# A change to a kernel

A Trainium2 kernel in raw Bass. Each change is traced through the code before it is run; then its result is given, and at the end why.

## The inputs

From the reference program:

~~~python
kernel_name = 'mk_xattn_ffn_d2_seqx_r4_6aefb0'
~~~

The reference program's inputs, by name, type and shape:

~~~text
x: float32 [8, 112, 256]
ctx_1024: float32 [8, 375, 256]
mask_SxS2_fk0: float32 [112, 375]
L0_xattn_w_q: float32 [256, 256]
L0_xattn_b_q: float32 [256]
L0_xattn_w_kv: float32 [256, 512]
L0_xattn_b_kv: float32 [512]
L0_xattn_w_out: float32 [256, 256]
L0_xattn_b_out: float32 [256]
L0_ffn_centroids: float32 [8, 256]
L0_ffn_Wp: float32 [256, 256]
L0_ffn_bp: float32 [256]
L0_ffn_W1: float32 [8, 256, 1024]
L0_ffn_b1: float32 [8, 1024]
L0_ffn_W2: float32 [8, 1024, 256]
L0_ffn_b2: float32 [8, 256]
L1_xattn_Wq: float32 [256, 256]
L1_xattn_Wkv: float32 [512, 256]
L1_xattn_Wout: float32 [256, 256]
L1_ffn_w1: float32 [1024, 256]
L1_ffn_conv_w: float32 [1024, 1, 3]
L1_ffn_conv_b: float32 [1024]
L1_ffn_w2: float32 [256, 1024]
~~~

## The kernel

This version passes the check below. Parts that the changes do not touch are left out, as marked.

~~~python
import concourse.bass as bass
from concourse import mybir
from contextlib import ExitStack
F32 = mybir.dt.float32
F32R = mybir.dt.float32r
BF16 = mybir.dt.bfloat16
I32 = mybir.dt.int32
U32 = mybir.dt.uint32
ALU = mybir.AluOpType
ACT = mybir.ActivationFunctionType
AX = mybir.AxisListType
B, S, D = 8, 112, 256
# ... lines 13 to 16 left out
T = B * S
DC = D // 128
HALF = T // 2
E, F = 8, 1024
FC = F // 128
LN_EPS = 1e-5
NR = 2.0 ** 23 * 1.5
GROUPS = 4
NT = (2 * T + E * 127) // 128
def product3(nc, out, w, x, first=True, last=True):
    ins = None
    for k, ((wh, wl), (xh, xl)) in enumerate(zip(w, x)):
        for n, (a, b) in enumerate(((wh, xh), (wh, xl), (wl, xh))):
            ins = nc.tensor.matmul(out, a, b, start=first and k == 0 and n == 0,
                                   stop=last and k == len(w) - 1 and n == 2)
    return ins
def xattn_ffn_kernel(nc, x, ctx, mask, w_q0, b_q0, w_kv0, b_kv0, w_out0, b_out0, centroids, w_p, b_p,
# ... lines 34 to 38 left out
    def pb(name, shape=(128, 512), dt=F32):
        return scope[-1].enter_context(nc.psum_tensor(name, list(shape), dt))
    phase_sems = []
    def sem(name):
        phase_sems.append(nc.alloc_semaphore(name))
        return phase_sems[-1]
# ... lines 45 to 52 left out
    with main:
        x_sb = sb("x_sb", [S, B, D])
        ident = sb("ident", [128, 128])
        ones = sb("ones", [128, 128])
        xn = sb("xn", [S, B, D])
        wu_t = sb("wu_t", [128, DC, F], F32R)
        wd_t = sb("wd_t", [128, FC, D], BF16)
# ... lines 60 to 66 left out
        with setup:
            id_zero = sem("id_zero")
            id_done = sem("id_done")
            with nc.Block() as block:
                @block.gpsimd
                def _(pool):
                    nc.gpsimd.memset(ident[:], 0.0).then_inc(id_zero, 1)
                    nc.gpsimd.memset(ones[:], 1.0).then_inc(id_zero, 1)
# ... lines 75 to 78 left out
        def chain(name):
            s = sem(name)
            n = [0]
            def bind(eng):
                def link(ins):
                    n[0] += 1
                    ins.then_inc(s, 1)
                    eng.wait_ge(s, n[0])
                return link
            return bind
        def attention_layer(tag, scale, sources, transposed, x_from, bias_q, bias_kv, bias_out, mask):
            st = ExitStack()
            scope.append(st)
            with st:
# ... lines 93 to 120 left out
                xnt = sb(f"{tag}_xnt", [128, 2, DC, HALF], F32R)
                qp = sb(f"{tag}_qp", [128, 2, DC, HALF], F32R)
# ... lines 123 to 131 left out
                s = pb(f"{tag}_s", (128, 2048))
                ring = [pb(f"{tag}_ring{i}") for i in range(4)]
# ... lines 134 to 200 left out
                def columns(b):
                    return slice(b * S, (b + 1) * S)
# ... lines 203 to 206 left out
                with nc.Block() as block:
                    @block.sync
                    def _(sp):
# ... lines 210 to 220 left out
                        def load_x(half):
                            bs = slice(4 * half, 4 * half + 4)
                            sp.dma_start(x_sb[:, bs], x_from.rearrange("b s d -> s b d")[:, bs]).then_inc(x_in[half], 16)
# ... lines 224 to 254 left out
                    def _(pool):
# ... lines 256 to 280 left out
                        def biased(b):
                            wait_read(pool, "bo")
                            pool.wait_ge(xn_out, 4 if b < 4 else 8)
                            g_.tensor_tensor(x_sb[:, b], x_sb[:, b], bo_all[:], ALU.add).then_inc(x_biased, 1)
# ... lines 285 to 326 left out
                    def _(act):
# ... lines 328 to 367 left out
                        def normal(half, c):
# ... lines 369 to 371 left out
                            a.activation(xnt[:, 0, c], bank("xt", half, c)[:, 0:HALF], ACT.Copy).then_inc(xt_hi, 1)
                        def queries(half, m):
                            wait_filled(act, "q", half, m)
                            src = bank("q", half, m)[:, 0:HALF]
# ... lines 376 to 382 left out
                        def odd_heads(half, m):
                            act.wait_ge(side_out, 1)
                            cols = slice(half * HALF, (half + 1) * HALF)
# ... lines 386 to 418 left out
                        a.activation(tick[:, 2:3], ones[0:1, 0:1], ACT.Exp)
# ... lines 420 to 478 left out
                    def _(dve):
                        v = nc.vector
                        def moments(half):
# ... lines 482 to 484 left out
                            for b in bs:
                                v.bn_stats(stats[:, b], x_sb[:, b]).then_inc(stats_out, 1)
# ... lines 487 to 489 left out
                        def normal(half):
                            dve.wait_ge(rstd_out, half + 1)
                            for b in range(4 * half, 4 * half + 4):
                                v.tensor_scalar(xn[:, b], x_sb[:, b], mv[:, b, 0:1], rstd[:, b:b + 1], ALU.subtract,
                                                ALU.mult).then_inc(xn_out, 1)
                        def weight(n, which):
# ... lines 496 to 499 left out
                            if which < 2:
                                for e in range(2):
                                    ins = v.tensor_tensor(by_row_group(lo, e), head_sorted(src, e),
                                                          by_row_group(hi, e).bitcast(F32), ALU.subtract)
                            else:
                                ins = v.tensor_tensor(lo, src, hi.bitcast(F32), ALU.subtract)
                            ins.then_inc(is_read("wt", which) if transposed else w_lo, 1)
# ... lines 507 to 510 left out
                        def first_keys(m):
                            dve.wait_ge(k_first, m + 1)
                            src, hi, lo = bank("k", 0, m)[:, 0:SKP], kp[:, 0, 0, m].bitcast(F32), kp[:, 0, 1, m]
                            if mask is None:
                                ins = v.scalar_tensor_tensor(lo, src, b_col[:, DC + m:DC + m + 1], hi, ALU.add, ALU.subtract)
                            else:
                                ins = v.tensor_tensor(lo, src, hi, ALU.subtract)
                            ins.then_inc(is_read("k", 0, m), 1)
                        def turned_x(half, c):
                            dve.wait_ge(xt_hi, DC * half + c + 1)
                            v.tensor_tensor(xnt[:, 1, c], bank("xt", half, c)[:, 0:HALF], xnt[:, 0, c].bitcast(F32),
                                            ALU.subtract).then_inc(is_read("xt", half, c), 1)
                        def queries(half, m):
                            dve.wait_ge(q_hi, DC * half + m + 1)
                            src, hi, lo = bank("q", half, m)[:, 0:HALF], qp[:, 0, m].bitcast(F32), qp[:, 1, m]
                            if mask is None:
                                ins = v.scalar_tensor_tensor(lo, src, b_col[:, m:m + 1], hi, ALU.add, ALU.subtract)
                            else:
                                ins = v.tensor_tensor(lo, src, hi, ALU.subtract)
                            ins.then_inc(is_read("q", half, m), 1)
                        def even_heads(half, m):
                            cols = slice(half * HALF, (half + 1) * HALF)
# ... lines 533 to 537 left out
                        def maxima(t, i):
                            dve.wait_ge(s_filled, t + 1)
                            pair = slice(2 * i, 2 * i + 2)
                            if mask is None:
                                v.reduce_max(mx[:, t % 2, pair], s[0:S].rearrange("p (r n) -> p r n", r=4)[:, pair, 0:SK],
                                             AX.X).then_inc(max_raw, 1)
                            else:
                                if t >= 2:
                                    wait_filled(dve, "et", t - 2, 2)
                                for r in (2 * i, 2 * i + 1):
                                    v.memset(tick[:, r % 2:r % 2 + 1], 0.0)
                                    ins = v.tensor_tensor_reduce(
                                        out=es[:, t % 2, r, 0:SK], in0=s[0:S, r * 512:r * 512 + SK], in1=mask_sb[:], scale=1.0,
                                        scalar=-3.0e38, op0=ALU.add, op1=ALU.max, accum_out=mx[:, t % 2, r:r + 1])
                                ins.then_inc(max_raw, 1)
                            dve.wait_ge(max_raw, 2 * t + i + 1)
                            v.tensor_scalar(shift[:, t % 2, pair], mx[:, t % 2, pair], -scale, None, ALU.mult)\
# ... lines 555 to 569 left out
                        def add(b):
                            wait_filled(dve, "y", b)
                            if mask is None:
                                dve.wait_ge(x_biased, b + 1)
                            v.tensor_tensor(x_sb[:, b, :], x_sb[:, b, :], bank("y", b)[0:S, 0:D], ALU.add)\
                                .then_inc(is_read("y", b), 1)
# ... lines 576 to 641 left out
                    def _(pe):
# ... lines 643 to 657 left out
                        def biases():
                            pe.wait_ge(row_out, 2)
                            wait_free(pe, "bias")
                            for i in range(2 * DC):
                                nc.tensor.matmul(bank("bias")[:, 2 * i:2 * i + 2], b_turned[0:1, i * 128:(i + 1) * 128],
                                                 ones[0:1, 0:2], start=True, stop=True)
                            for c in range(DC):
                                last = nc.tensor.matmul(bank("bias")[:, 64 + c * S:64 + (c + 1) * S],
                                                        b_row[0:1, 2 * D + c * 128:2 * D + (c + 1) * 128], ones[0:1, 0:S],
# ... lines 667 to 708 left out
                        def turned_x(half, c):
                            pe.wait_ge(xn_out, 4 * half + 4)
                            wait_free(pe, "xt", half, c)
                            for i in range(4):
                                last = nc.tensor.transpose(bank("xt", half, c)[:, i * S:(i + 1) * S],
                                                           xn[:, 4 * half + i, c * 128:(c + 1) * 128], ident[0:S, 0:S])
                            last.then_inc(is_filled("xt", half, c), 1)
                        def queries(half, m):
# ... lines 717 to 720 left out
                            product(bank("q", half, m)[:, 0:HALF], [(wr[:, 0, 0, k, ms], wr[:, 1, 0, k, ms]) for k in range(DC)],
                                    [(xnt[:, 0, k], xnt[:, 1, k]) for k in range(DC)]).then_inc(is_filled("q", half, m), 1)
                        def scores(t):
# ... lines 724 to 733 left out
                            for n, (i, j) in enumerate(((0, 0), (0, 1), (1, 0))):
                                for r in range(4):
                                    rows = slice(32 * r, 32 * r + 32)
                                    last = nc.tensor.matmul(s[0:S, r * 512:r * 512 + SKP], qz[rows, e, i, c, columns(b)],
# ... lines 738 to 844 left out
        def experts_phase():
            st = ExitStack()
            scope.append(st)
            with st:
# ... lines 849 to 925 left out
                hb = [pb(f"ex_h{i}", (128, 1024)) for i in range(2)]
                yb = [pb(f"ex_y{i}") for i in range(2)]
                tb = [pb(f"ex_t{i}") for i in range(2)]
# ... lines 929 to 987 left out
                with nc.Block() as block:
# ... lines 989 to 1079 left out
                    def _(act):
                        a = nc.scalar
                        a.activation(cen_sq, cen[:], ACT.Square, accum_out=cen_s[:, 0:1]).then_inc(cen_ss, 1)
                        a.activation(tick[:], ones[0:1, 0:1], ACT.Gelu)
# ... lines 1084 to 1108 left out
                        for half in range(2):
# ... lines 1110 to 1114 left out
                            act.dma_start(xn_rows.rearrange("(b s) d -> s b d", s=S)[:, bs], xn[:, bs]).then_inc(xn_kept, 16)
# ... lines 1116 to 1133 left out
                        for n in range(4):
                            act.wait_ge(wt_ps, n + 1)
                            dst = wu_t[:, n] if n < 2 else wd_t[:, 4 * (n - 2):4 * (n - 1)].rearrange("p c d -> p (c d)")
                            a.activation(dst, hb[n % 2][:], ACT.Copy).then_inc(wt_out, 1)
                    @block.vector
                    def _(dve):
                        link = link_dve(dve)
                        v = nc.vector
                        for b in range(B + 2):
                            if b < B:
                                v.bn_stats(stats[:, b], x_sb[:, b]).then_inc(stats_out, 1)
# ... lines 1145 to 1147 left out
                            if b >= 2:
                                dve.wait_ge(rstd_out, b - 1)
                                v.tensor_scalar(xn[:, b - 2], x_sb[:, b - 2], mv[:, b - 2, 0:1], rstd[:, b - 2:b - 1],
# ... lines 1151 to 1194 left out
                        link(v.tensor_scalar(n_tiles[:], n_tiles[:], NR, NR, ALU.add, ALU.subtract))
# ... lines 1196 to 1209 left out
                        link(v.tensor_scalar(tile_f[:], tile_f[:], NR, NR, ALU.add, ALU.subtract))
# ... lines 1211 to 1270 left out
                        for n, w in enumerate((wu, wd)):
                            flat = w[:].rearrange("p a b -> p (a b)")
                            link(v.tensor_scalar(flat, flat, wrec[:, n:n + 1], NR, ALU.mult, ALU.add))
                            link(v.tensor_scalar(flat, flat, NR, -1.0, ALU.subtract, ALU.max))
                            v.tensor_scalar(flat, flat, 1.0, None, ALU.min).then_inc(wq_out, 1)
                        for b in range(B):
                            dve.wait_ge(back_in[b], 32)
                            for j in range(2):
                                if j:
                                    dve.wait_ge(added, 2 * b + 1)
                                v.scalar_tensor_tensor(x_sb[:, b], back[:, j, b], share[:, j, b:b + 1], x_sb[:, b],
                                                       ALU.mult, ALU.add).then_inc(added, 1)
                    @block.tensor
                    def _(pe):
# ... lines 1285 to 1293 left out
                        def turned_x(b):
# ... lines 1295 to 1297 left out
                            for c in range(DC):
                                last = nc.tensor.transpose(wide4[b % 4][:, c * S:(c + 1) * S], xn[:, b, c * 128:(c + 1) * 128],
# ... lines 1300 to 1325 left out
                        for m in range(DC):
                            last = nc.tensor.matmul(tb[1][0:S, 32:32 + E], ones[:, 0:S], cen_t2[:, m], start=m == 0, stop=m == 1)
# ... lines 1328 to 1349 left out
                        def turn(i):
                            pe.wait_ge(xg_in[i % 3], 16 * (i // 3 + 1))
                            if i >= 2:
                                pe.wait_ge(xg_out, i - 1)
                            for c in range(DC):
                                last = nc.tensor.transpose(tb[i % 2][:, c * 128:(c + 1) * 128],
                                                           xg[:, i % 3, c * 128:(c + 1) * 128], ident[:])
                            last.then_inc(xg_ps, 1)
                        def up(i):
                            pe.wait_ge(xg_out, i + 1)
                            pe.wait_ge(w1_in[i % 3], 16 * (i // 3 + 1))
                            if i >= 2:
                                pe.wait_ge(h_out, 2 * i - 2)
                            for f in range(FC):
                                for k in range(DC):
                                    last = nc.tensor.matmul(hb[i % 2][:, f * 128:(f + 1) * 128],
                                                            w1_s[:, i % 3, k, f * 128:(f + 1) * 128],
                                                            xg_t[:, i % 2, k * 128:(k + 1) * 128], start=k == 0, stop=k == 1)
                                if f % 4 == 3:
                                    last.then_inc(h_ps, 1)
                        def down(i):
                            pe.wait_ge(h_out, 2 * i + 2)
                            pe.wait_ge(w2_out, i + 1)
                            if i >= 2:
                                pe.wait_ge(e_out, i - 1)
                            for f in range(FC):
                                last = nc.tensor.matmul(yb[i % 2][:, 0:D], h_t[:, i % 2, f], w2_s[:, i % 2, f * D:(f + 1) * D],
                                                        start=f == 0, stop=f == FC - 1)
                            last.then_inc(e_ps, 1)
                        pe.wait_ge(source_out, 1)
                        turn(0)
                        turn(1)
                        up(0)
                        for i in range(NT):
                            if i + 2 < NT:
                                turn(i + 2)
                            if i + 1 < NT:
                                up(i + 1)
                            down(i)
                        pe.wait_ge(ws_out, 2)
                        pe.wait_ge(xg_out, NT)
                        nc.tensor.matmul(tb[0][:, 0:2], ones[:], wsum[:], start=True, stop=True).then_inc(ws_ps, 1)
                        pe.wait_ge(h_out, 2 * NT)
                        for n in range(4):
                            pe.wait_ge(wq_out, n // 2 + 1)
                            if n >= 2:
                                pe.wait_ge(wt_out, n - 1)
                            for i in range(8):
                                if n < 2:
                                    src = wu[:, i, n * 128:(n + 1) * 128]
                                else:
                                    c = 4 * (n - 2) + i // 2
                                    src = wd[:, i % 2, c * 128:(c + 1) * 128]
                                last = nc.tensor.transpose(hb[n % 2][:, i * 128:(i + 1) * 128], src, ident[:])
                            last.then_inc(wt_ps, 1)
            end_phase()
        def bit_ffn_phase():
            st = ExitStack()
            scope.append(st)
            with st:
                HB = B // 2
                cw = sb("cw", [128, FC, 3])
                cb = sb("cb", [128, FC])
                stats = sb("bf_stats", [S, B, 6])
                mv = sb("bf_mv", [S, B, 2])
                std = sb("bf_std", [S, B])
                rstd = sb("bf_rstd", [S, B])
                shift_x = sb("bf_shift_x", [S, B])
                am = sb("bf_am", [S, 2, B])
                rs = sb("bf_rs", [S, 2, B])
                dq = sb("bf_dq", [S, 2, B])
                xr = sb("bf_xr", [S, B, D])
                xh_t = sb("bf_xh_t", [128, 2, DC, T], F32R)
                conv = sb("bf_conv", [128, 2, HB, S])
                hs = sb("bf_hs", [128, FC, T])
                hr = sb("bf_hr", [128, 2, HALF])
                hq = sb("bf_hq", [128, FC, T], BF16)
                peak = sb("bf_peak", [S, B, FC])
                diag = sb("bf_diag", [S, B, S])
                tick = sb("bf_tick", [1, 1])
                pt = pb("bf_t", (128, 1024))
# ... lines 1431 to 1442 stand in the diff
                t_lo = sem("bf_t_lo")
                u_ps = sem("bf_u_ps")
                c_mid = sem("bf_c_mid")
                c_left = sem("bf_c_left")
                c_right = sem("bf_c_right")
                s_out = sem("bf_s_out")
                m_out = sem("bf_m_out")
                a_ps = sem("bf_a_ps")
                a_out = sem("bf_a_out")
                dg = sem("bf_dg")
                r_ps = sem("bf_r_ps")
                hr_out = sem("bf_hr_out")
                hq_out = sem("bf_hq_out")
                d_ps = sem("bf_d_ps")
                d_out = sem("bf_d_out")
                stored = sem("bf_stored")
                link_dve = chain("bf_dve_chain")
                def batches(half):
                    return range(HB * half, HB * half + HB)
                def columns(half):
                    return slice(half * HALF, (half + 1) * HALF)
                with nc.Block() as block:
                    @block.sync
                    def _(sp):
                        sp.dma_start(cw[:], conv_w.rearrange("(c p) o k -> p c (o k)", p=128)).then_inc(c_in, 16)
                        sp.dma_start(cb[:], conv_b.rearrange("(c p) -> p c", p=128),
                                     allow_slow_non_contiguous=True).then_inc(c_in, 16)
                        for half in range(2):
                            sp.wait_ge(d_out, HB * half + HB)
                            bs = slice(HB * half, HB * half + HB)
                            sp.dma_start(out.rearrange("b s d -> s b d")[:, bs], x_sb[:, bs]).then_inc(stored, 16)
                        sp.wait_ge(stored, 32)
                    @block.scalar
                    def _(act):
                        a = nc.scalar
                        act.wait_ge(var_out, 1)
                        a.activation(std[:], mv[:, :, 1], ACT.Sqrt).then_inc(std_out, 1)
                        a.activation(tick[:], ones[0:1, 0:1], ACT.Silu)
                        act.wait_ge(shift_out, 2)
                        for b in range(B):
                            a.activation(xn[:, b], x_sb[:, b], ACT.Identity, bias=shift_x[:, b:b + 1],
                                         scale=rstd[:, b:b + 1]).then_inc(xn_out, 1)
                        act.wait_ge(c_in, 32)
                        def upper(half):
                            act.wait_ge(t_ps, half + 1)
                            a.activation(xh_t[:, 0, :, columns(half)],
                                         pt[:].rearrange("p (c n) -> p c n", c=2)[:, :, 0:HALF], ACT.Copy).then_inc(t_hi, 1)
                        def middle(half, j):
                            n = FC * half + j
                            act.wait_ge(u_ps, n + 1)
                            if n >= 2:
                                act.wait_ge(s_out, n - 1)
                            a.activation(conv[:, n % 2].rearrange("p b s -> p (b s)"), pu[n % 3][:, 0:HALF], ACT.Identity,
                                         bias=cb[:, j:j + 1], scale=cw[:, j, 1:2]).then_inc(c_mid, 1)
                        def silu(half, j):
                            n = FC * half + j
                            act.wait_ge(c_right, n + 1)
                            a.activation(hs[:, j, columns(half)], conv[:, n % 2].rearrange("p b s -> p (b s)"),
                                         ACT.Silu).then_inc(s_out, 1)
                        def diagonal(half):
                            act.wait_ge(a_out, half + 1)
                            for b in batches(half):
                                last = a.activation(diag[:, b], ident[0:S, 0:S], ACT.Identity, scale=rs[:, 1, b:b + 1])
                            last.then_inc(dg, 1)
                        for half in range(2):
                            upper(half)
                            middle(half, 0)
                            for j in range(FC):
                                if j + 1 < FC:
                                    middle(half, j + 1)
                                silu(half, j)
                                if half and j == 3:
                                    diagonal(0)
                        diagonal(1)
                    @block.vector
                    def _(dve):
                        link = link_dve(dve)
                        v = nc.vector
                        for b in range(B):
                            v.bn_stats(stats[:, b], x_sb[:, b]).then_inc(stats_out, 1)
                        for b in range(B):
                            dve.wait_ge(stats_out, b + 1)
                            v.bn_aggr(mv[:, b], stats[:, b]).then_inc(stats_out, 1)
                        dve.wait_ge(stats_out, 2 * B)
                        v.tensor_scalar(mv[:, :, 1], mv[:, :, 1], LN_EPS, None, ALU.add).then_inc(var_out, 1)
                        dve.wait_ge(std_out, 1)
                        v.reciprocal(rstd[:], std[:]).then_inc(shift_out, 1)
                        dve.wait_ge(shift_out, 1)
                        v.scalar_tensor_tensor(shift_x[:], mv[:, :, 0], -1.0, rstd[:], ALU.mult, ALU.mult).then_inc(shift_out, 1)
                        def scales(which, half, wide_am, am_of):
                            bs = slice(HB * half, HB * half + HB)
                            link(v.tensor_reduce(am[:, which, bs], wide_am, AX.X, ALU.max, apply_absolute_value=True))
                            link(v.tensor_scalar(am[:, which, bs], am[:, which, bs], 1e-5, None, ALU.max))
                            link(v.reciprocal(rs[:, which, bs], am[:, which, bs]))
                            link(v.tensor_scalar(dq[:, which, bs], am[:, which, bs], wmean[0:S, am_of:am_of + 1], 1.0 / 127.0,
                                                 ALU.mult, ALU.mult))
                            return v.tensor_scalar(rs[:, which, bs], rs[:, which, bs], 127.0, None, ALU.mult)
                        def quantized(half):
                            dve.wait_ge(xn_out, HB * half + HB)
# ... lines 1542 to 1549 stand in the diff
                        def lower(half):
                            dve.wait_ge(t_hi, half + 1)
                            v.tensor_tensor(xh_t[:, 1, :, columns(half)],
                                            pt[:].rearrange("p (c n) -> p c n", c=2)[:, :, 0:HALF],
                                            xh_t[:, 0, :, columns(half)].bitcast(F32), ALU.subtract).then_inc(t_lo, 1)
                        def taps(half, j):
                            n = FC * half + j
                            u = pu[n % 3][:, 0:HALF].rearrange("p (b s) -> p b s", b=HB)
                            dve.wait_ge(c_mid, n + 1)
                            v.scalar_tensor_tensor(conv[:, n % 2, :, 1:S], u[:, :, 0:S - 1], cw[:, j, 0:1], conv[:, n % 2, :, 1:S],
                                                   ALU.mult, ALU.add).then_inc(c_left, 1)
                            dve.wait_ge(c_left, n + 1)
                            v.scalar_tensor_tensor(conv[:, n % 2, :, 0:S - 1], u[:, :, 1:S], cw[:, j, 2:3],
                                                   conv[:, n % 2, :, 0:S - 1], ALU.mult, ALU.add).then_inc(c_right, 1)
                        def highest(half, j):
                            n = FC * half + j
                            dve.wait_ge(a_ps, n + 1)
                            v.tensor_reduce(peak[:, HB * half:HB * half + HB, j], pa[n % 2][0:S, :].rearrange("p (b f) -> p b f", b=HB),
                                            AX.X, ALU.max, apply_absolute_value=True).then_inc(m_out, 1)
                        def token_scale(half):
                            dve.wait_ge(m_out, FC * half + FC)
                            scales(1, half, peak[:, HB * half:HB * half + HB], 1).then_inc(a_out, 1)
                        def rounded(half, j):
                            n = FC * half + j
                            dve.wait_ge(r_ps, half + 1)
                            v.tensor_tensor(hr[:, n % 2], hs[:, j, columns(half)], pr[:, 0:HALF], ALU.mult).then_inc(hr_out, 1)
                            dve.wait_ge(hr_out, n + 1)
# ... lines 1577 to 1590 stand in the diff
                        for j in range(FC):
                            taps(1, j)
                            if j < 2:
                                highest(0, FC - 2 + j)
                            if j >= 2:
                                highest(1, j - 2)
                            if j == 2:
                                token_scale(0)
                            if j >= 5:
# ... lines 1600 to 1612 stand in the diff
                    def _(pe):
                        def turned(half):
                            pe.wait_ge(xh_out, HB * half + HB)
                            if half:
                                pe.wait_ge(t_lo, half)
                            for c in range(DC):
                                for i, b in enumerate(batches(half)):
                                    last = nc.tensor.transpose(pt[:, c * 512 + i * S:c * 512 + (i + 1) * S],
                                                               xr[:, b, c * 128:(c + 1) * 128], ident[0:S, 0:S])
                            last.then_inc(t_ps, 1)
                        def up(half, j):
                            n = FC * half + j
                            if j == 0:
                                pe.wait_ge(t_lo, half + 1)
                            if n >= 3:
                                pe.wait_ge(c_right, n - 2)
                            for k in range(DC):
                                for part in range(2):
                                    last = nc.tensor.matmul(pu[n % 3][:, 0:HALF], wu_t[:, k, j * 128:(j + 1) * 128],
                                                            xh_t[:, part, k, columns(half)], start=k + part == 0,
                                                            stop=k + part == 2)
                            last.then_inc(u_ps, 1)
                        def highest(half, j):
                            n = FC * half + j
                            pe.wait_ge(s_out, n + 1)
                            if n >= 2:
                                pe.wait_ge(m_out, n - 1)
                            for i, b in enumerate(batches(half)):
                                last = nc.tensor.transpose(pa[n % 2][0:S, i * 128:(i + 1) * 128], hs[:, j, b * S:(b + 1) * S],
                                                           ident[:])
                            last.then_inc(a_ps, 1)
                        def spread(half):
                            pe.wait_ge(dg, half + 1)
# ... lines 1646 to 1660 stand in the diff
                            if j >= 2:
                                highest(0, j - 2)
                        turned(1)
                        for j in range(FC):
                            up(1, j)
                            if j < 2:
                                highest(0, FC - 2 + j)
                            if j >= 2:
                                highest(1, j - 2)
                            if j == 5:
# ... lines 1671 to 1683 stand in the diff
        attention_layer("a0", DH ** -0.5, by_row((w_q0, w_kv0[:, 0:D], w_kv0[:, D:2 * D], w_out0)), False, x,
                        b_q0, b_kv0, b_out0, None)
        experts_phase()
        attention_layer("a1", D ** -0.5, by_row((w_q1, w_kv1[0:D], w_kv1[D:2 * D], w_out1)), True, None,
                        None, None, None, mask)
        bit_ffn_phase()
_INS = ["x", "ctx_1024", "mask_SxS2_fk0", "L0_xattn_w_q", "L0_xattn_b_q", "L0_xattn_w_kv", "L0_xattn_b_kv",
        "L0_xattn_w_out", "L0_xattn_b_out", "L0_ffn_centroids", "L0_ffn_Wp", "L0_ffn_bp", "L0_ffn_W1", "L0_ffn_b1",
        "L0_ffn_W2", "L0_ffn_b2", "L1_xattn_Wq", "L1_xattn_Wkv", "L1_xattn_Wout", "L1_ffn_w1", "L1_ffn_conv_w",
        "L1_ffn_conv_b", "L1_ffn_w2"]
def kernel(**inputs):
    import numpy as _np
    import concourse.bacc as _bacc
    from concourse import mybir as _mybir
    from concourse.bass_utils import run_bass_kernel_spmd as _run
    nc = _bacc.Bacc("TRN2", target_bir_lowering=False, num_devices=1)
    arrays, args = {}, []
    for name in _INS:
        a = _np.ascontiguousarray(inputs[name])
        arrays[f"in_{name}"] = a
        args.append(nc.dram_tensor(f"in_{name}", a.shape, _mybir.dt.from_np(a.dtype), kind="ExternalInput").ap())
    args.append(nc.dram_tensor("out_x", (B, S, D), _mybir.dt.float32, kind="ExternalOutput").ap())
    xattn_ffn_kernel(nc, *args)
    r = _run(nc, [arrays], core_ids=[0])
    return r.results[0]["out_x"]
~~~

## The check

Each version is built for the chip and then run in the instruction-level simulator with its race detector on. The run must end, and the outputs must be finite and agree with the reference within bounds. A version can fail by a data race, a semaphore race, a deadlock, NaN or inf, wrong values, a read of memory that it has not written, or a refusal by the build. The simulator fills memory that was never written with NaN and refuses most reads of bytes that still belong to an earlier tile.

## Change 1, to the kernel above

~~~diff
--- before.py
+++ after.py
@@ -1431,12 +1431,14 @@
                 pu = [pb(f"bf_u{i}") for i in range(3)]
                 pa = [pb(f"bf_a{i}") for i in range(2)]
                 pr = pb("bf_r")
+                pd = [[pt[:, 0:512], pt[:, 512:1024]] * 2, [pu[0], pu[1], pu[2], pa[0]]]
                 c_in = sem("bf_c_in")
                 stats_out = sem("bf_stats_out")
                 var_out = sem("bf_var_out")
                 std_out = sem("bf_std_out")
                 shift_out = sem("bf_shift_out")
                 xn_out = sem("bf_xn_out")
+                xq_out = sem("bf_xq_out")
                 xh_out = sem("bf_xh_out")
                 t_ps = sem("bf_t_ps")
                 t_hi = sem("bf_t_hi")
@@ -1542,8 +1544,9 @@
                             bs = slice(HB * half, HB * half + HB)
                             link(scales(0, half, xn[:, bs], 0))
                             for b in batches(half):
-                                ins = v.tensor_scalar(xr[:, b], xn[:, b], rs[:, 0, b:b + 1], NR, ALU.mult, ALU.add)
-                            link(ins)
+                                v.tensor_scalar(xr[:, b], xn[:, b], rs[:, 0, b:b + 1], NR, ALU.mult, ALU.add).then_inc(xq_out, 1)
+                        def dequantized(half):
+                            dve.wait_ge(xq_out, HB * half + HB)
                             for b in batches(half):
                                 v.tensor_scalar(xr[:, b], xr[:, b], NR, dq[:, 0, b:b + 1], ALU.subtract, ALU.mult)\
                                     .then_inc(xh_out, 1)
@@ -1577,14 +1580,17 @@
                             v.tensor_scalar(hq[:, j, columns(half)], hr[:, n % 2], NR, NR, ALU.add, ALU.subtract).then_inc(hq_out, 1)
                         def add(b):
                             dve.wait_ge(d_ps, b + 1)
-                            v.scalar_tensor_tensor(x_sb[:, b, :], pt[0:S, (b % 2) * 512:(b % 2) * 512 + D], dq[:, 1, b:b + 1],
+                            v.scalar_tensor_tensor(x_sb[:, b, :], pd[b // HB][b % HB][0:S, 0:D], dq[:, 1, b:b + 1],
                                                    x_sb[:, b, :], ALU.mult, ALU.add).then_inc(d_out, 1)
                         quantized(0)
+                        dequantized(0)
                         quantized(1)
                         lower(0)
                         dve.wait_ge(c_in, 32)
                         for j in range(FC):
                             taps(0, j)
+                            if j == 2:
+                                dequantized(1)
                             if j >= 2:
                                 highest(0, j - 2)
                         lower(1)
@@ -1600,13 +1606,14 @@
                                 rounded(0, j - 5)
                         for j in range(FC - 2, FC):
                             highest(1, j)
+                        token_scale(1)
                         for j in range(3, FC):
                             rounded(0, j)
-                        token_scale(1)
-                        for b in batches(0):
-                            add(b)
                         for j in range(FC):
                             rounded(1, j)
+                            if j in (3, 5):
+                                add(j - 3)
+                                add(j - 2)
                         for b in batches(1):
                             add(b)
                     @block.tensor
@@ -1646,15 +1653,25 @@
                             nc.tensor.matmul(pr[:, 0:HALF], ones[0:S, :],
                                              diag[:, HB * half:HB * half + HB].rearrange("p b s -> p (b s)"),
                                              start=True, stop=True).then_inc(r_ps, 1)
-                        def down(b):
-                            if b >= 2:
-                                pe.wait_ge(d_out, b - 1)
-                            else:
-                                pe.wait_ge(t_lo, 2)
-                            for j in range(FC):
-                                last = nc.tensor.matmul(pt[0:S, (b % 2) * 512:(b % 2) * 512 + D], hq[:, j, b * S:(b + 1) * S],
-                                                        wd_t[:, j], start=j == 0, stop=j == FC - 1)
-                            last.then_inc(d_ps, 1)
+                        def down(pair):
+                            pe.wait_ge(hq_out, FC)
+                            for b in (2 * pair, 2 * pair + 1):
+                                if b >= 2:
+                                    pe.wait_ge(d_out, b - 1)
+                                else:
+                                    pe.wait_ge(t_lo, 2)
+                                for j in range(FC):
+                                    last = nc.tensor.matmul(pd[0][b][0:S, 0:D], hq[:, j, b * S:(b + 1) * S], wd_t[:, j],
+                                                            start=j == 0, stop=j == FC - 1)
+                                last.then_inc(d_ps, 1)
+                        def down_last(j):
+                            pe.wait_ge(hq_out, FC + j + 1)
+                            for i in range(HB):
+                                b = HB + i
+                                last = nc.tensor.matmul(pd[1][i][0:S, 0:D], hq[:, j, b * S:(b + 1) * S], wd_t[:, j],
+                                                        start=j == 0, stop=j == FC - 1)
+                                if j == FC - 1:
+                                    last.then_inc(d_ps, 1)
                         turned(0)
                         for j in range(FC):
                             up(0, j)
@@ -1671,13 +1688,14 @@
                                 spread(0)
                         for j in range(FC - 2, FC):
                             highest(1, j)
-                        pe.wait_ge(hq_out, FC)
-                        for b in batches(0):
-                            down(b)
                         spread(1)
-                        pe.wait_ge(hq_out, 2 * FC)
-                        for b in batches(1):
-                            down(b)
+                        down(0)
+                        pe.wait_ge(m_out, 2 * FC)
+                        for j in range(3):
+                            down_last(j)
+                        down(1)
+                        for j in range(3, FC):
+                            down_last(j)
             end_phase()
         def by_row(weights):
             return [w.rearrange("(c p) n -> p c n", p=128) for w in weights]
~~~

### Trace

1. The hunks in order.
   - Hunk 1 adds the list `pd` and the semaphore `xq_out`. Half 0 maps to the two banks of `pt`, alternating; half 1 maps to `pu[0]`, `pu[1]`, `pu[2]`, `pa[0]`.
   - Hunk 2 splits `quantized`: its multiply-add now increments `xq_out` per batch, and `dequantized` waits on it and writes `xr`, incrementing `xh_out`.
   - Hunk 3 makes `add(b)` read `pd`, and places `dequantized(0)` first and `dequantized(1)` at j == 2 of the first tap loop.
   - Hunk 4 moves `token_scale(1)` ahead of `rounded(0, 3..7)` and puts `add(0..3)` inside the loop of `rounded(1, j)`.
   - Hunk 5 replaces `down(b)` by `down(pair)` and `down_last(j)`.
   - Hunk 6 issues `spread(1)` before `down(0)`, drops `pe.wait_ge(hq_out, FC)` in front, and interleaves `down_last` with `down(1)`.

2. Space and operands. `pt` is 1024 fp32 per partition, two banks; with three `pu`, two `pa` and one `pr` there are eight banks, and `pd` allocates none. Both kinds of entry of `pd` slice to `[0:S, 0:D]`, 256 fp32 inside one bank. `add` has one PSUM tensor, one SBUF tensor and an SBUF pointer scalar, which VectorE allows. That closes legality.

3. Does `xq_out` order the in-place rewrite of `xr`? Half 0 makes 4 increments, and `dequantized(0)` waits for 4. `quantized(1)` brings it to 8, and `dequantized(1)` waits for 8. All increments come from VectorE's queue, and each full count needs every earlier write, so `HB * half + HB` closes it. `dq[:, 0, ...]` is produced under `link`, which waits, and `link(scales(...))` waits for `rs`.

4. Can delaying `dequantized(1)` hang the start? `turned(1)` waits for `xh_out` 8 and stands after all `up(0, j)`. `up(0, 3)` waits for `c_right` 1, from `taps(0, 0)`. On VectorE, `taps(0, 2)` needs only `c_mid` 3, which needs `up(0, 2)`, which waits on no later VectorE work. So `dequantized(1)` is reached. No cycle here.

5. Are the banks of `pd[1]` free when `down_last(0)` starts? The last tap inputs are n = 13, 14, 15 in `pu[1]`, `pu[2]`, `pu[0]`. Their reads end at `c_right` 16, which `silu` waits for before `s_out` 16, which `highest(1, 7)` on TensorE waits for. `pa[0]` last holds n = 14, and its reduction increments `m_out`; TensorE holds `pe.wait_ge(m_out, 2 * FC)`. With 16 increments all peaks are read. That line closes the bank reuse.

6. Accumulation. In `down_last`, four groups are open at once, one per bank, and each j = 0 matmul has `start`. The groups of `down(1)` use `pt`. The Trainium skill's PSUM page clears written-bits over one bank and the quadrants written, so no group clears another's bits.

7. Wait cycle at the tail. VectorE: `token_scale(1)`, `rounded(0, 3..7)`, `rounded(1, 0..3)`, `add(0)`, `add(1)`, `rounded(1, 4)`, `rounded(1, 5)`, `add(2)`, `add(3)`, the rest. TensorE: `spread(1)` needs `dg` 2, from `diagonal(1)`, from `a_out` 2, from `token_scale(1)`, already passed. `down(0)` needs `hq_out` 8 and `t_lo` 2, giving `d_ps` 2 for the first adds. `down_last(0..2)` needs `hq_out` 9, 10, 11, issued before those adds. `down(1)` needs `d_out` 1 and 2, then gives `d_ps` 3 and 4. `down_last(3..7)` needs `hq_out` up to 16, with `rounded(1, 7)` ahead of `add(4)`. Every wait can be met, so there is no deadlock.

8. Reuse of `pt` in `down(pair)`: b = 2 writes bank 0 after `d_out` 1, b = 3 writes bank 1 after `d_out` 2. b = 0 and 1 wait for `t_lo` 2, the last `lower`. Ordered.

9. What guards `pr`, a single bank shared by both halves? The writer is `spread(half)`: `pe.wait_ge(dg, half + 1)` followed directly by the matmul into `pr[:, 0:HALF]`. The readers are `rounded(half, j)`: `dve.wait_ge(r_ps, half + 1)` and then `tensor_tensor(hr[...], hs[...], pr[:, 0:HALF], ALU.mult)`. So `spread(1)` must come after `rounded(0, 7)` has read `pr`.

10. In the earlier text two things gave that order. TensorE waited `hq_out` FC before its down work and `spread(1)`; and `token_scale(1)`, the source of `a_out` 2, stood after `rounded(0, 3..7)`. Hunk 6 removes the first from ahead of `spread(1)`, since `hq_out` FC now stands inside `down(0)`, one line later. Hunk 4 removes the second.

11. Running the new order. VectorE completes `rounded(0, 0..2)`, `highest(1, 6)`, `highest(1, 7)`, then `token_scale(1)`: `a_out` becomes 2. ScalarE's `diagonal(1)` waits only for `a_out` 2, makes four small activations into `diag[:, 4:8]` and raises `dg` to 2. TensorE has finished `highest(1, 7)` and goes straight to the matmul into `pr`. Meanwhile VectorE goes on to `rounded(0, 3)` through `rounded(0, 7)`, each reading all 448 columns of `pr` with only `r_ps` 1 required.

12. Is there any other edge from `rounded(0, 3..7)` to `spread(1)`? Their increments are `hr_out` and `hq_out`. `hr_out` is waited on by VectorE alone, `hq_out` only by `down` and `down_last`, after `spread(1)`. `a_out` 2 precedes those reads, and `dg` 2 waits only for `a_out` 2. There is no edge, so a TensorE write and VectorE reads meet on the same bytes and bank unordered.

13. Consequences. Five pairs of ten instructions run on VectorE, while four `[112, 112]` activations and one matmul stand between `a_out` 2 and the write, so real overlap is likely. The PSUM page names such a meeting a bank collision. Values would also suffer: tokens of half 0 could be scaled with half 1's factors in blocks j = 3..7. That is the same fault seen later than the race.

14. Weighing. Placement of `dequantized`, the new banks, accumulation groups and tail waits close. The unordered overwrite of `pr` holds on every schedule, since no semaphore path joins the accesses. The forecast is a data race on `pr` between the matmul of `spread(1)` and the reads of `rounded(0, 3..7)`, reported ahead of any wrong value.

Verdict before the run: it fails with a data race (chance of passing: 4 in 100).

### Result

The version failed with a data race.

~~~text
PsumBankConflict: PSUM bank conflict (core 0): PE WRITE(bf_r) and the earlier DVE READ(bf_r) both use PSUM bank 7, partitions 0-31, and nothing orders them: the earlier instruction is DVE instruction #1120 and engine PE is only synchronized with DVE instructions through #1117.
Prior Instruction I-10577 : DVE TensorTensor wait:S[bf_r_ps]>=1 out=[dt.float32@bf_hr_set:[[896, 128], [1, 448]]] in=[dt.float32@bf_hs_set+3584:[[7168, 128], [1, 448]], dt.float32@bf_r_set:[[512, 128], [1, 448]]] op=AluOpType.mult  update:S[bf_hr_out]++1
Current Instruction I-10837 :  PE Matmult wait:S[bf_dg]>=2 out=[dt.float32@bf_r_set:[[512, 128], [1, 448]]] in=[dt.float32@bf_diag_set+448:[[896, 112], [1, 448]], dt.float32@ones_set:[[128, 112], [1, 128]]] start_tensor_calc=True stop_tensor_calc=True tile_size=(128, 128) tile_position=(0, 0)  update:S[bf_r_ps]++1
~~~

## Trying a fix

Steps 9 to 12 found it: I-10837 is the matmul of `spread(1)` and I-10577, DVE #1120, a `pr` read of `rounded(0, j)`, past the #1117 that PE has covered. A repair must hold `spread(1)` for `hr_out` FC, the count after the eighth such read.

~~~diff
--- before.py
+++ after.py
@@ -1689,4 +1689,5 @@
                         for j in range(FC - 2, FC):
                             highest(1, j)
+                        pe.wait_ge(hr_out, FC)
                         spread(1)
                         down(0)
~~~

Each `rounded` read of `pr` increments `hr_out`, so eight increments cover all half-0 reads. The new risk is a cycle, but `rounded(0, 3..7)` waits only for `r_ps` 1 and for the `hr_out` increments of its own first instructions, while `rounded(1, 0)` needs `r_ps` 2 and so increments after the wait. The reused banks and the `d_ps` and `d_out` counts recount correctly. A second fault hidden behind this one is possible, though none shows in the printed lines. Chance of passing: 92 in 100.

The patched version passed the check.

The run confirms that the added wait orders the second write of `pr` after the first half's reads and closes no cycle in the simulator; the patched version was not run on a chip. The patch cures the fault. It gives up the overlap of `spread(1)` with `rounded(0, 3..7)`, while `token_scale(1)` and `diagonal(1)` stay early. `pe.wait_ge(hq_out, FC)` in the same place, which was not run, would also order it, since each `hq_out` increment follows its `hr_out` increment. So the wait need not be on `hr_out`, as the "must" above has it.

## Why change 1 failed

The deciding rule is the message's own: two engines used one PSUM bank and "nothing orders them". Before the change, the wait for `hq_out` FC ahead of the down work, the place of `token_scale(1)` after `rounded(0, 7)`, and the `d_out` waits of `down(2)` and `down(3)` each gave that order.

A chip could be harmed too, if the two accesses meet in time: the Trainium skill's PSUM page says a TensorE write and a VectorE read colliding on one bank and quadrant raise `PSUM_COLLISION` and return wrong data.

The trace in hindsight. The forecast was right. Step 12 decided it: no semaphore path leads from `rounded(0, 3..7)` to `spread(1)`; the message agrees.

Step 4, "needs only `c_mid` 3": false. `taps(0, 2)` also waits for `c_left` 3, from its own first instruction, and `c_mid` 3 needs `s_out` 1 as well. Both are met, so there is still no cycle.

Step 10, "two things gave that order": three did. The old `down(2)` and `down(3)`, ahead of `spread(1)`, waited for `d_out` 1 and 2, from adds queued after `rounded(0, 7)`.

The patched version, which keeps every hunk and adds one wait, shows no fault in the tail waits, `pd` banks or `dequantized` in the simulator.

To carry over. When a change moves a producer earlier, or moves a wait past a write to a buffer that is used again (here one PSUM bank shared by two halves), list the reads of the old contents that may still be pending and check that each is ordered before the new write. Between two engines that order takes a semaphore path from the last such read of each reading engine to the write.
